# A change to a kernel

A Trainium2 kernel in raw Bass. Each change is traced through the code before it is run; then its result is given, and at the end why.

## The inputs

From the reference program:

~~~python
kernel_name = 'mk_cond_seq_d4_seqx_r4_7ec04a'
~~~

The reference program's inputs, by name, type and shape:

~~~text
x: float32 [4, 512, 256]
condB_gatescore: float32 [4]
itok_B_0_15: int32 [4]
itok_B_0_7: int32 [4]
itok_B_34_63: int32 [4]
fside_Bx16xSxS_0: float32 [4, 16, 512, 512]
mask_Bx1xSxS_bk0: bool [4, 1, 512, 512]
L0_cond_Wq: float32 [256, 256]
L0_cond_bq: float32 [256]
L0_cond_Wk: float32 [256, 256]
L0_cond_bk: float32 [256]
L0_cond_Wv: float32 [256, 256]
L0_cond_bv: float32 [256]
L0_cond_Wo: float32 [256, 256]
L0_cond_bo: float32 [256]
L0_cond_W1: float32 [256, 1024]
L0_cond_b1: float32 [1024]
L0_cond_W2: float32 [1024, 256]
L0_cond_b2: float32 [256]
L0_cond_gamma1: float32 [256]
L0_cond_beta1: float32 [256]
L0_cond_gamma2: float32 [256]
L0_cond_beta2: float32 [256]
L1_cond_down_W: float32 [64, 256]
L1_cond_down_b: float32 [64]
L1_cond_up_W: float32 [256, 64]
L1_cond_up_b: float32 [256]
L1_cond_expert_W: float32 [16, 64, 64]
L1_cond_expert_b: float32 [16, 64]
L1_cond_domain_emb: float32 [16, 64]
L1_cond_ln_gamma: float32 [256]
L1_cond_ln_beta: float32 [256]
L2_cond_Wi: float32 [8, 256, 1024]
L2_cond_bi: float32 [8, 1024]
L2_cond_Wo: float32 [8, 1024, 256]
L2_cond_bo: float32 [8, 256]
L2_cond_gamma: float32 [8, 256]
L2_cond_beta: float32 [8, 256]
L3_cond_W_ada: float32 [256, 512]
L3_cond_b_ada: float32 [512]
L3_cond_Wq: float32 [256, 256]
L3_cond_bq: float32 [256]
L3_cond_Wk: float32 [256, 256]
L3_cond_bk: float32 [256]
L3_cond_Wv: float32 [256, 256]
L3_cond_bv: float32 [256]
L3_cond_Wo: float32 [256, 256]
L3_cond_bo: float32 [256]
L3_cond_W1: float32 [256, 1024]
L3_cond_b1: float32 [1024]
L3_cond_W2: float32 [1024, 256]
L3_cond_b2: float32 [256]
L3_cond_g2: float32 [256]
L3_cond_beta2: float32 [256]
~~~

## The kernel

This version passes the check below. Parts that the changes do not touch are left out, as marked.

~~~python
from contextlib import ExitStack
import concourse.bass as bass
from concourse import mybir
P = 128
B, S, D, F = 4, 512, 256, 1024
H, DH = 16, 16
NT = S // P
ND = D // P
NF = F // P
A = 64
E16, E8 = 16, 8
GH = 4
NG = H // GH
HH = H // 2
UNITS = H * NT
QUADS = UNITS // GH
PT_RING = 8
BIAS_RING = 3
NEG = -1e30
PARTS_Q = 5
PARTS_K = 3
STACK = [(0, 2, 0, 0), (2, 3, 1, 0), (5, 3, 2, 0)]
ALU = mybir.AluOpType
ACT = mybir.ActivationFunctionType
AX_X = mybir.AxisListType.X
F32 = mybir.dt.float32
BF16 = mybir.dt.bfloat16
I32 = mybir.dt.int32
U8 = mybir.dt.uint8
TWO_PI = 6.283185307179586
PI_HI = 6.28125
PI_MID = round((TWO_PI - PI_HI) * 2 ** 23) / 2 ** 23
PI_LO = TWO_PI - PI_HI - PI_MID
PI_LIMIT = 3.1415925
ROUND = 12582912.0
RSQRT_MAGIC = 1597463007.0
ATTENTIONS = [(0, 0), (1, 0), (0, 1), (1, 1), (2, 0), (3, 0), (2, 1), (3, 1)]
ATT = {sl: a for a, sl in enumerate(ATTENTIONS)}
ALL_UNITS = UNITS * len(ATTENTIONS)
BIASED = {a: n for n, a in enumerate(a for a, (_, l) in enumerate(ATTENTIONS) if l == 1)}
TURN_LAG = 2
ACT_LAG = 3
VEC_LAG = 3
SUM_AT = 9
VALUES_AT = 7 + 2
SPREAD_AT = 13
SPREAD_COPY_AT = 14
NORM_AT = 15
OUT_AT = NORM_AT - 2 * GH + 1
EVENTS = []
def at(tick, engine, step, *args):
    EVENTS.append((tick, engine, step, args))
def plan_norm(t, s, k):
    at(t, "v", "stats", s, k)
    at(t + 1, "v", "rsqrt", s, k)
    at(t + 1, "v", "apply", s, k)
    if k in (3, 4, 5):
        at(t + 1, "v", "apply_late", s, k)
def plan_turn(t, s, k):
    at(t, "pe", "turn_tokens", s, k)
    at(t + 1, "v", "feature_half", s, k)
    at(t + 1, "a", "feature_half", s, k)
def plan_qkv(t, s, l):
    at(t, "pe", "qk", s, l, 0)
    at(t, "pe", "qk", s, l, 1)
    at(t + 3, "pe", "qk", s, l, 2)
    at(t + 3, "pe", "qk", s, l, 3)
    for i in range(4):
        u = t + 1 + 3 * (i // 2)
        at(u, "a", "hi", s, l, i)
        at(u + 1, "v", "rest", s, l, i)
        at(u + 1, "a", "mid", s, l, i)
        at(u + 2, "v", "lo", s, l, i)
    at(t + 4, "pe", "v", s, l, 0)
    at(t + 6, "pe", "v", s, l, 1)
    at(t + 5, "v", "v", s, l, 0)
    at(t + 7, "v", "v", s, l, 1)
def plan_ffn(t, s, f):
    for j, dt in enumerate((0, 0, 1, 2, 2, 3, 4, 4)):
        at(t + dt, "pe", "hidden", s, f, j)
        at(t + dt + 1, "a", "gelu", s, f, j)
    for i in range(NT):
        at(t + 6 + i, "pe", "ff_out", s, f, i)
    at(t + 8, "v", "ff_add", s, f, 0)
    at(t + 10, "v", "ff_add", s, f, 1)
def plan_out(t, s, l):
    for i in range(2):
        at(t + i, "pe", "project", s, l, i)
        at(t + i + 1, "v", "residual", s, l, i)
def plan_d1(t, s):
    plan_norm(t, s, 0)
    plan_turn(t + 2, s, 0)
    plan_qkv(t + 4, s, 0)
def plan_d2(t, s):
    plan_out(t, s, 0)
    plan_norm(t + 2, s, 1)
    at(t + 3, "p", "res_l0", s)
    plan_turn(t + 4, s, 1)
    plan_ffn(t + 6, s, 0)
    t += 17
    at(t, "pe", "turn_expert", s)
    plan_turn(t, s, 2)
    at(t + 1, "v", "expert", s)
    at(t + 2, "pe", "down", s)
    at(t + 2, "a", "down", s)
    at(t + 3, "pe", "expert", s)
    at(t + 3, "a", "expert", s)
    at(t + 4, "pe", "up", s)
    at(t + 4, "v", "up_add", s)
    plan_norm(t + 5, s, 3)
    t += 7
    plan_turn(t, s, 3)
    at(t + 1, "p", "res_l2", s)
    plan_ffn(t + 2, s, 1)
    t += 13
    plan_norm(t, s, 4)
    plan_norm(t + 2, s, 5)
    plan_turn(t + 4, s, 4)
    plan_qkv(t + 6, s, 1)
def plan_d3(t, s):
    plan_out(t, s, 1)
    plan_norm(t + 2, s, 6)
    at(t + 3, "p", "res_l3", s)
    plan_turn(t + 4, s, 5)
    plan_ffn(t + 6, s, 2)
    at(t + 17, "a", "store", s)
D1_LEN = 12
_t = lambda a: UNITS * a
plan_d1(-D1_LEN, 0)
at(0, "v", "setup_angles")
at(0, "a", "setup_sin")
plan_d1(4, 1)
at(20, "v", "setup_silu")
at(21, "pe", "setup")
at(22, "v", "setup_weights")
plan_d2(_t(1) + OUT_AT, 0)
plan_d2(_t(2) + OUT_AT, 1)
plan_d3(_t(3) + OUT_AT, 0)
plan_d1(_t(3) + OUT_AT + 18, 2)
plan_d3(_t(4) + OUT_AT, 1)
plan_d1(_t(4) + OUT_AT + 18, 3)
plan_d2(_t(5) + OUT_AT, 2)
plan_d2(_t(6) + OUT_AT, 3)
plan_d3(_t(7) + OUT_AT, 2)
plan_d3(_t(8) + OUT_AT, 3)
LAST = max(e[0] for e in EVENTS)
FIRST = min(e[0] for e in EVENTS)
def dense_steps(engine):
    steps = {}
    for t, e, step, args in EVENTS:
        if e == engine:
            steps.setdefault(t, []).append((step, args))
    return steps
def order(engine, step, key):
    found = sorted(((t, n, key(args)) for n, (t, e, st, args) in enumerate(EVENTS) if e == engine and st == step),
                   key=lambda x: x[:2])
    out = {}
    for _, _, k in found:
        out.setdefault(k, len(out))
    return out
TURN = order("pe", "turn_tokens", lambda a: a)
FFN = order("pe", "hidden", lambda a: a[:2])
QKV = order("pe", "qk", lambda a: a[:2])
OUTP = order("pe", "project", lambda a: a[:2])
D2 = order("pe", "down", lambda a: a[0])
D3 = order("a", "store", lambda a: a[0])
assert QKV == ATT and OUTP == ATT
LOADS_A = 12
LOADS_B = 9 + 2 * 7 + 6 + 3 + 4 + 1
PAR = 8
BIAS_TILES = QUADS * len(BIASED)
def build(nc, T, out):
    with ExitStack() as ctx:
        def sb(name, shape, dt=F32):
            return ctx.enter_context(nc.sbuf_tensor(name, shape, dt))
        def sem(name):
            return ctx.enter_context(nc.semaphore(name))
# ... lines 178 to 203 left out
        xy = [sb(f"xy{i}", [P, NT, D]) for i in range(2)]
# ... lines 205 to 207 left out
        parts = [sb(f"parts{i}", [P, 3, S], BF16) for i in range(2)]
# ... lines 209 to 226 left out
        stats = sb("stats", [P, NT, 6])
        mv = sb("mv", [P, NT, 2])
# ... lines 229 to 238 left out
        q_dram = nc.dram_tensor("q_parts", (H, PARTS_Q, DH, S), BF16).ap()
        k_dram = nc.dram_tensor("k_parts", (H, PARTS_K, DH, S), BF16).ap()
        ada_dram = nc.dram_tensor("ada_rows", (B, 2 * D), F32).ap()
        bank = [ctx.enter_context(nc.psum_tensor(f"bank{i}", [P, S], F32)) for i in range(8)]
        score_bank, turn_bank, ctx_bank, dense_bank = bank[0:2], bank[2:4], bank[4], bank[5:8]
# ... lines 244 to 268 left out
        lo_done = sem("lo_done")
        parts_out = [sem(f"parts_out{i}") for i in range(4)]
# ... lines 271 to 286 left out
        g_done = sem("g_done")
# ... lines 288 to 290 left out
        ad_psum = sem("ad_psum")
        ad_act = sem("ad_act")
        ad_wt = sem("ad_wt")
        vec = sem("vec")
# ... lines 295 to 297 left out
        def unit(U):
            a, u = divmod(U, UNITS)
            l = ATTENTIONS[a][1]
            g, t, j = u // (NT * GH), u // GH % NT, u % GH
            return a, l, g, t, j, GH * g + j, (t + 1) * P if l == 0 else S
        def bias_tile(U):
            return BIASED[U // UNITS] * QUADS + U % UNITS // GH
        def prob_of(U):
            _, l, _, _, j, _, n = unit(U)
            return prob[:, U % 3, 0:n] if l == 0 else bias[:, bias_tile(U) % BIAS_RING, j, :]
        def res_count(s, layer):
            name, n = {0: ("res_l0", 2), 2: ("res_l2", 1), 3: ("res_l3", 1)}[layer]
            total = 0
            for _, _, step, args in sorted((t, i, st, a) for i, (t, e, st, a) in enumerate(EVENTS)
                                           if e == "p" and st.startswith("res")):
                total += 2 if step == "res_l0" else 1
                if step == name and args[0] == s:
                    return total
        def load_bias(eng, n):
            a = [x for x in BIASED if BIASED[x] == n // QUADS][0]
            g, t = divmod(n % QUADS, NT)
            src = T["fside_Bx16xSxS_0"][ATTENTIONS[a][0], g * GH:(g + 1) * GH, t * P:(t + 1) * P, :]
            eng.dma_start(bias[:, n % BIAS_RING, :, :], src.rearrange("h p k -> p h k")).then_inc(bias_in[n % BIAS_RING], 16)
        @block.sync
        def _(sp):
            sp.dma_start(xy[0][:], T["x"][0].rearrange("(t p) d -> p t d", p=P)).then_inc(x_in[0], 16)
            sp.dma_start(norm_w[0][:, 0:2], T["L0_cond_gamma1"].rearrange("(c p) -> p c", p=P)).then_inc(load_a, 16)
            sp.dma_start(norm_w[0][:, 2:4], T["L0_cond_beta1"].rearrange("(c p) -> p c", p=P)).then_inc(load_a, 16)
# ... lines 326 to 329 left out
                sp.dma_start(bqk[0][:, 2 * c + 1:2 * c + 2], T["L0_cond_bk"][c * P:(c + 1) * P].unsqueeze(1)).then_inc(load_a, 16)
            sp.dma_start(wv[0][:], T["L0_cond_Wv"].rearrange("(c p) n -> p c n", p=P)).then_inc(load_a, 16)
            sp.dma_start(bv[0][:], T["L0_cond_bv"].partition_broadcast(P)).then_inc(load_a, 16)
            sp.dma_start(idx[:, 0:B], T["itok_B_0_15"].unsqueeze(0)).then_inc(load_a, 16)
            sp.dma_start(idx[:, B:2 * B], T["itok_B_0_7"].unsqueeze(0)).then_inc(load_a, 16)
            sp.dma_start(xy[1][:], T["x"][1].rearrange("(t p) d -> p t d", p=P)).then_inc(x_in[1], 16)
            def weights(n, w1_src, w2_src):
                if n:
                    sp.wait_ge(f1_psum, NF * n)
                sp.dma_start(w1[:], w1_src.rearrange("(c p) n -> p c n", p=P)).then_inc(w1_in, 16)
                if n:
                    sp.wait_ge(f2_psum, 2 * n)
                sp.dma_start(w2[:], w2_src.rearrange("(c p) n -> p c n", p=P)).then_inc(w2_in, 16)
            def stacks(s, l):
                a = ATT[s, l]
                for i in range(4):
                    c, is_k = i // 2, i % 2
                    hs = slice(c * HH, (c + 1) * HH)
                    if a:
                        sp.wait_ge(stack_in[c], 96 * a)
                    sp.wait_ge(lo_done, 4 * a + i + 1)
                    dram, n = (k_dram, PARTS_K) if is_k else (q_dram, PARTS_Q)
                    for j in range(n):
                        sp.dma_start(dram[hs, j].rearrange("h d t -> h (d t)"),
                                     parts[i % 2][:, j % 3, :]).then_inc(parts_out[i], 16)
                for c in range(2):
                    hs = slice(c * HH, (c + 1) * HH)
                    sp.wait_ge(parts_out[2 * c], 16 * PARTS_Q * (a + 1))
                    sp.wait_ge(parts_out[2 * c + 1], 16 * PARTS_K * (a + 1))
                    if a:
                        sp.wait_ge(s_psum, UNITS * (a - 1) + UNITS // 2 * (c + 1))
                    for r, k, q0, k0 in STACK:
                        rows = slice(r * DH, (r + k) * DH)
                        sp.dma_start(qs[rows, hs, :],
                                     q_dram[hs, q0:q0 + k].rearrange("h p d t -> (p d) h t")).then_inc(stack_in[c], 16)
                        sp.dma_start(ks[rows, hs, :],
                                     k_dram[hs, k0:k0 + k].rearrange("h p d t -> (p d) h t")).then_inc(stack_in[c], 16)
            def next_input(s):
                sp.wait_ge(wo_done, 2 * ATT[s - 2, 1] + 2)
                sp.dma_start(xy[s % 2][:], T["x"][s].rearrange("(t p) d -> p t d", p=P)).then_inc(x_in[s], 16)
            def block_2(s):
                if D2[s]:
                    last = [x for x in D2 if D2[x] == D2[s] - 1][0]
                    sp.wait_ge(hT_a, TURN[last, 4] + 1)
                    sp.wait_ge(hT_v, TURN[last, 4] + 1)
# ... lines 375 to 379 left out
                sp.dma_start(b1[1][:], T["L2_cond_bi"][bass.ds(e8, 1)].rearrange("a (j p) -> p (a j)", p=P)).then_inc(par_in, 16)
                for j, name in enumerate(["L2_cond_bo", "L2_cond_gamma", "L2_cond_beta"]):
                    sp.dma_start(l2row[:, j, :], T[name][bass.ds(e8, 1)].rearrange("a d -> (a d)").partition_broadcast(P)).then_inc(par_in, 16)
                if not D2[s]:
                    sp.wait_ge(ada_out, 16)
                sp.dma_start(ada[:], ada_dram[s].partition_broadcast(P)).then_inc(par_in, 16)
                if D2[s]:
                    sp.wait_ge(mask_neg, NT * D2[s])
                sp.dma_start(maskraw[:], T["mask_Bx1xSxS_bk0"][s, 0].rearrange("(t p) k -> p t k", p=P)).then_inc(mask_in, 16)
                weights(FFN[s, 1], T["L2_cond_Wi"][bass.ds(e8, 1)].rearrange("a d f -> (a d) f"),
                        T["L2_cond_Wo"][bass.ds(e8, 1)].rearrange("a d f -> (a d) f"))
            def layer_0(s):
                weights(FFN[s, 0], T["L0_cond_W1"], T["L0_cond_W2"])
            def layer_3(s):
                weights(FFN[s, 2], T["L3_cond_W1"], T["L3_cond_W2"])
# ... lines 395 to 420 left out
        def _(pool):
            n_const = [0]
            def const(ins):
                n_const[0] += 1
                ins.then_inc(consts, 1)
                pool.wait_ge(consts, n_const[0])
# ... lines 427 to 432 left out
            def late(dst, src):
                pool.dma_start(dst, src).then_inc(load_b, 16)
# ... lines 435 to 475 left out
            pool.wait_ge(setup_p, 1)
            pool.tensor_scalar(wq[1][:], wq[1][:], 0.25, None, ALU.mult).then_inc(setup_p, 1)
            pool.wait_ge(setup_p, 2)
            pool.tensor_scalar(bqk[1][:, 0:4:2], bqk[1][:, 0:4:2], 0.25, None, ALU.mult).then_inc(setup_p, 1)
            pool.wait_ge(setup_p, 3)
            pool.wait_ge(setup_v, SETUP_ADA)
            pool.dma_start(ada_dram, ada4).then_inc(ada_out, 16)
            pooled = [0]
            def res(ins):
                pooled[0] += 1
                ins.then_inc(res_pool, 1)
                pool.wait_ge(res_pool, pooled[0])
            def res_l0(s):
                pool.wait_ge(tok, NT * TURN[s, 1] + NT)
                res(pool.tensor_tensor(x1[:], x1[:], xy[s % 2][:], ALU.subtract))
                res(pool.tensor_tensor(x1[:], x1[:], b2[0][:].unsqueeze(1).broadcast_to([P, NT, D]), ALU.add))
            def res_l2(s):
                pool.wait_ge(par_in, 16 * PAR * (D2[s] + 1))
                pool.wait_ge(t_psum, TURN[s, 3] + 1)
                res(pool.tensor_tensor(xy[s % 2][:], xy[s % 2][:], l2row[:, 0:1, :].broadcast_to([P, NT, D]), ALU.add))
            def res_l3(s):
                pool.wait_ge(tok, NT * TURN[s, 5] + NT)
                res(pool.tensor_tensor(x1[:], x1[:], b2[1][:].unsqueeze(1).broadcast_to([P, NT, D]), ALU.add))
            neg = [0]
            def mask_term(s, t):
                pool.wait_ge(mask_in, 16 * (D2[s] + 1))
                neg[0] += 1
                pool.tensor_scalar(negmask[:, t, :], maskraw[:, t, :], NEG, None, ALU.mult).then_inc(mask_neg, 1)
                pool.wait_ge(mask_neg, neg[0])
            def mask_quad(n):
                pool.wait_ge(bias_in[n % BIAS_RING], 16 * (n // BIAS_RING + 1))
                b_n = bias[:, n % BIAS_RING, :, :]
                pool.tensor_tensor(b_n, b_n, negmask[:, n % NT:n % NT + 1, :].broadcast_to([P, GH, S]),
                                   ALU.add).then_inc(masked, 1)
                pool.wait_ge(masked, n + 1)
            steps, do = dense_steps("p"), {"res_l0": res_l0, "res_l2": res_l2, "res_l3": res_l3}
            for U in range(FIRST, LAST + 1):
                V = U + MASK_AHEAD
# ... lines 514 to 521 left out
        def _(act):
            def exponentials(U):
                a, l, g, t, j, hd, n = unit(U)
                u = U % UNITS
                act.wait_ge(max_done, U + 1)
                if l == 0:
                    if U >= 3:
                        act.wait_ge(pt_psum, U - 2)
                    act.activation(prob_of(U), score_bank[U % 2][:, 0:n], ACT.Exp, bias=mrow[:, a % 2, u:u + 1],
                                   accum_out=rsum[:, a % 2, u:u + 1]).then_inc(p_done, 1)
                else:
                    act.activation(prob_of(U), prob_of(U), ACT.Exp, scale=-1.0, bias=mrow[:, a % 2, u:u + 1],
                                   accum_out=rsum[:, a % 2, u:u + 1]).then_inc(p_done, 1)
            def copy(U):
                a, l, g, t, j, hd, n = unit(U)
                act.wait_ge(pt_psum, U + 1)
                if U >= PT_RING:
                    act.wait_ge(ctx_psum, (U - PT_RING) // GH + 1)
                act.activation(pT[:, U % PT_RING, 0:n // P, :],
                               turn_bank[U % 2][:, 0:n].rearrange("p (k q) -> p k q", q=P),
                               ACT.Identity).then_inc(pt_a, 1)
                if U % GH == GH - 1 and a in BIASED and bias_tile(U) + BIAS_RING < BIAS_TILES:
                    load_bias(act, bias_tile(U) + BIAS_RING)
            def spread_copy(p):
                act.wait_ge(spread_psum, p + 1)
                if p:
                    act.wait_ge(ctx_norm, p)
                act.activation(spread[:], ctx_bank[:, 2 * P:4 * P], ACT.Identity).then_inc(spread_done, 1)
            def feature_half(s, k):
                act.wait_ge(t_psum, TURN[s, k] + 1)
                w = {0: 0, 1: 1, 5: 2}.get(k)
                if w is None:
                    act.activation(hT[:, 0, :], dense_bank[0][:], ACT.Identity).then_inc(hT_a, 1)
                else:
                    act.activation(hT[:, 0, :], dense_bank[0][:], ACT.Identity, scale=norm_w[w][:, 0:1],
                                   bias=norm_w[w][:, 2:3]).then_inc(hT_a, 1)
            def hi(s, l, i):
                a = ATT[s, l]
                act.wait_ge(qk_psum, 4 * a + i + 1)
                n = PARTS_K if i % 2 else PARTS_Q
                if i >= 2:
                    act.wait_ge(parts_out[i - 2], 16 * n * (a + 1))
                elif a:
                    act.wait_ge(parts_out[i + 2], 16 * n * a)
                act.activation(parts[i % 2][:, 0, :], dense_bank[QK_BANK[i]][:], ACT.Identity,
                               bias=bqk[l][:, i:i + 1]).then_inc(hi_done, 1)
            def mid(s, l, i):
                act.wait_ge(rest_done, 4 * ATT[s, l] + i + 1)
                act.activation(parts[i % 2][:, 1, :], rest[i % 2], ACT.Identity).then_inc(mid_done, 1)
            def gelu(s, f, j):
                n = FFN[s, f]
                if n == 0 and j == 0:
                    act.wait_ge(ada_out, 16)
                if f == 1 and j == 0:
                    act.wait_ge(par_in, 16 * PAR * (D2[s] + 1))
                act.wait_ge(f1_psum, NF * n + j + 1)
                act.activation(gT[:, j, :], dense_bank[FF_BANK[j]][:], ACT.Gelu_apprx_sigmoid if f == 2 else ACT.Gelu,
                               bias=b1[f][:, j:j + 1]).then_inc(g_done, 1)
            def down(s):
                act.wait_ge(ad_psum, 5 * D2[s] + 2)
                act.activation(aT, dense_bank[0][0:A, :], ACT.Gelu, bias=down_b[:]).then_inc(ad_act, 1)
            def expert(s):
                act.wait_ge(ad_psum, 5 * D2[s] + 3)
                act.wait_ge(ad_wt, 2 * D2[s] + 2)
                act.activation(eT[0:A, :], dense_bank[1][0:A, :], ACT.Identity, bias=exp_b[:, 2:3]).then_inc(ad_act, 1)
            def store(s):
                act.wait_ge(ff_done, 2 * FFN[s, 2] + 2)
                act.dma_start(out[s].rearrange("(t p) d -> p t d", p=P), x1[:]).then_inc(stored, 16)
            def setup_sin():
                act.wait_ge(setup_v, SETUP_ANGLES)
                act.activation(sin_t[:, 14:16, :], sin_t[:, 12:14, :], ACT.Sin).then_inc(setup_a, 1)
                act.wait_ge(setup_a, 1)
                act.activation(sin_t[:, 16:18, :], sin_t[:, 14:16, :], ACT.Exp, scale=-1.0).then_inc(setup_a, 1)
# ... lines 595 to 599 left out
            for U in range(FIRST, max(LAST + 1, ALL_UNITS + NORM_AT)):
                V = U - ACT_LAG
# ... lines 602 to 605 left out
                V = U - SPREAD_COPY_AT
# ... lines 607 to 615 left out
        def _(v):
            n_setup = [0]
            def step(ins):
                n_setup[0] += 1
                ins.then_inc(setup_v, 1)
                v.wait_ge(setup_v, n_setup[0])
            count = [0]
            def link(ins):
                count[0] += 1
                ins.then_inc(vec, 1)
                v.wait_ge(vec, count[0])
            r = lambda i: sin_t[:, i, :]
            def setup_scale():
                v.wait_ge(load_a, 16 * LOADS_A)
                step(v.tensor_scalar(wq[0][:], wq[0][:], 0.25, None, ALU.mult))
                step(v.tensor_scalar(bqk[0][:, 0:4:2], bqk[0][:, 0:4:2], 0.25, None, ALU.mult))
                assert n_setup[0] == SETUP_SCALE
            def setup_angles():
                v.wait_ge(setup_p, 1)
                step(v.tensor_scalar(r(2), r(0), 0.01, None, ALU.mult))
                step(v.scalar_tensor_tensor(out=r(3), in0=r(2), scalar=-64.0, in1=r(0), op0=ALU.mult, op1=ALU.add))
                step(v.scalar_tensor_tensor(out=r(4), in0=r(2), scalar=-32.0, in1=r(3), op0=ALU.mult, op1=ALU.add))
                step(v.scalar_tensor_tensor(out=r(5), in0=r(2), scalar=-4.0, in1=r(4), op0=ALU.mult, op1=ALU.add))
                step(v.scalar_tensor_tensor(out=r(1), in0=r(5), scalar=0.01, in1=r(2), op0=ALU.mult, op1=ALU.add))
                step(v.tensor_scalar(r(2), r(1), 4000.0, None, ALU.mult))
                step(v.tensor_scalar(r(3), r(2), freq, None, ALU.mult))
                for i, quarter in ((0, 0.0), (1, 0.25)):
                    step(v.tensor_scalar(r(4), r(3), 1.0 / TWO_PI, quarter, ALU.mult, ALU.add))
                    step(v.tensor_scalar(r(5), r(4), ROUND, None, ALU.add))
                    step(v.tensor_scalar(r(6), r(5), ROUND, None, ALU.subtract))
                    step(v.scalar_tensor_tensor(out=r(7), in0=r(6), scalar=-PI_HI, in1=r(3), op0=ALU.mult, op1=ALU.add))
                    step(v.scalar_tensor_tensor(out=r(8), in0=r(6), scalar=-PI_MID, in1=r(7), op0=ALU.mult, op1=ALU.add))
                    step(v.scalar_tensor_tensor(out=r(9), in0=r(6), scalar=-PI_LO, in1=r(8), op0=ALU.mult, op1=ALU.add))
                    step(v.tensor_scalar(r(10), r(9), quarter * TWO_PI, PI_LIMIT, ALU.add, ALU.min))
                    step(v.tensor_scalar(r(12 + i), r(10), -PI_LIMIT, None, ALU.max))
                assert n_setup[0] == SETUP_ANGLES
            def setup_silu():
                v.wait_ge(setup_a, 2)
                step(v.tensor_scalar(sin_t[:, 18:20, :], sin_t[:, 16:18, :], 1.0, None, ALU.add))
                step(v.reciprocal(sin_t[:, 20:22, :], sin_t[:, 18:20, :]))
                step(v.tensor_tensor(sin_t[:, 22:24, :], sin_t[:, 20:22, :], sin_t[:, 14:16, :], ALU.mult))
                assert n_setup[0] == SETUP_SILU
            def setup_weights():
                v.wait_ge(setup_t, 3)
                step(v.tensor_tensor(ada4, dense_bank[0][0:B, :], b_ada, ALU.add))
                step(v.tensor_scalar(ada4[:, 0:D], ada4[:, 0:D], 1.0, None, ALU.add))
                assert n_setup[0] == SETUP_ADA
                step(v.tensor_copy(down_t[:], dense_bank[1][:, 0:ND * A].rearrange("p (c a) -> p c a", a=A)))
                step(v.tensor_copy(up_t[0:A, :], dense_bank[2][0:A, 0:D]))
                assert n_setup[0] == SETUP_V
            def state(s, k):
                return x1 if k in (1, 6) else xy[s % 2]
            def stats_of(s, k):
                if k == 0:
                    v.wait_ge(x_in[s], 16)
                for t in range(NT):
                    count[0] += 1
                    v.bn_stats(stats[:, t, :], state(s, k)[:, t, :]).then_inc(vec, 1)
                v.wait_ge(vec, count[0])
                for t in range(NT):
                    count[0] += 1
                    v.bn_aggr(mv[:, t, :], stats[:, t, :]).then_inc(vec, 1)
                v.wait_ge(vec, count[0])
            def rsqrt(s, k):
                var, bits, guess, sq = nwt[:, 0, :], nwt[:, 1, :], rstd[:], nwt[:, 2, :]
                link(v.tensor_scalar(var, mv[:, :, 1], 1e-12 if k == 4 else 1e-5, None, ALU.add))
                link(v.tensor_scalar(bits.bitcast(I32), var.bitcast(I32), 1, None, ALU.logical_shift_right))
                link(v.tensor_scalar(guess.bitcast(I32), bits.bitcast(I32), -1.0, RSQRT_MAGIC, ALU.mult, ALU.add))
                for _ in range(3):
                    link(v.tensor_tensor(sq, guess, guess, ALU.mult))
                    link(v.scalar_tensor_tensor(out=bits, in0=sq, scalar=-0.5, in1=var, op0=ALU.mult, op1=ALU.mult))
                    link(v.scalar_tensor_tensor(out=guess, in0=bits, scalar=1.5, in1=guess, op0=ALU.add, op1=ALU.mult))
            def norm_rows(k):
                return {3: (ln1[:, 0, :], ln1[:, 1, :]), 4: (l2row[:, 1, :], l2row[:, 2, :]),
                        5: (ada[:, 0:D], ada[:, D:2 * D])}[k]
            def apply(s, k):
                if k in (0, 1, 6):
                    for t in range(NT):
                        v.tensor_scalar(h[:, t, :], state(s, k)[:, t, :], mv[:, t, 0:1], rstd[:, t:t + 1],
                                        ALU.subtract, ALU.mult).then_inc(tok, 1)
                else:
                    y = xy[s % 2]
                    if k == 4:
                        v.wait_ge(par_in, 16 * PAR * (D2[s] + 1))
                    for t in range(NT):
                        count[0] += 1
                        v.scalar_tensor_tensor(out=y[:, t, :], in0=y[:, t, :], scalar=mv[:, t, 0:1], in1=norm_rows(k)[0],
                                               op0=ALU.subtract, op1=ALU.mult).then_inc(vec, 1)
                    v.wait_ge(vec, count[0])
            def apply_late(s, k):
                y = xy[s % 2]
                for t in range(NT):
                    ins = v.scalar_tensor_tensor(out=y[:, t, :], in0=y[:, t, :], scalar=rstd[:, t:t + 1],
                                                 in1=norm_rows(k)[1], op0=ALU.mult, op1=ALU.add)
                    if k == 4:
                        count[0] += 1
                        ins.then_inc(vec, 1)
                    else:
                        ins.then_inc(tok, 1)
                if k == 4:
                    v.wait_ge(vec, count[0])
            def feature_half(s, k):
                v.wait_ge(t_psum, TURN[s, k] + 1)
                w = {0: 0, 1: 1, 5: 2}.get(k)
                if w is None:
                    v.tensor_copy(hT[:, 1, :], dense_bank[1][:]).then_inc(hT_v, 1)
                else:
                    v.tensor_scalar(hT[:, 1, :], dense_bank[1][:], norm_w[w][:, 1:2], norm_w[w][:, 3:4],
                                    ALU.mult, ALU.add).then_inc(hT_v, 1)
            def rest_of(s, l, i):
                v.wait_ge(hi_done, 4 * ATT[s, l] + i + 1)
                v.scalar_tensor_tensor(out=rest[i % 2], in0=dense_bank[QK_BANK[i]][:], scalar=bqk[l][:, i:i + 1],
                                       in1=parts[i % 2][:, 0, :], op0=ALU.add, op1=ALU.subtract).then_inc(rest_done, 1)
            def lo(s, l, i):
                v.wait_ge(mid_done, 4 * ATT[s, l] + i + 1)
                v.tensor_tensor(parts[i % 2][:, 2, :], rest[i % 2], parts[i % 2][:, 1, :],
                                ALU.subtract).then_inc(lo_done, 1)
            def values_out(s, l, i):
                a = ATT[s, l]
                if a < 2:
                    v.wait_ge(consts, CONSTS)
                v.wait_ge(v_psum, 2 * a + i + 1)
                for t in (2 * i, 2 * i + 1):
                    v.tensor_tensor(va[a % 2][:, t, :, 0:DH],
                                    dense_bank[V_BANK[i]][:, (t % 2) * D:(t % 2 + 1) * D].rearrange("p (h d) -> p h d", d=DH),
                                    bv[l][:].rearrange("p (h d) -> p h d", d=DH), ALU.add).then_inc(v_done, 1)
            def pairs(psum):
                return psum[:].rearrange("p (t d) -> p t d", d=D)
            def residual(s, l, i):
                if i == 0 and l == 0 and D3_BEFORE[s]:
                    v.wait_ge(stored, 16 * D3_BEFORE[s])
                if i == 0 and l == 1 and D3[s]:
                    v.wait_ge(stored, 16 * D3[s])
                v.wait_ge(wo_psum, 2 * ATT[s, l] + i + 1)
                tt = slice(2 * i, 2 * i + 2)
                link(v.tensor_tensor(x1[:, tt, :], pairs(dense_bank[i]), xy[s % 2][:, tt, :], ALU.add))
                v.tensor_tensor(x1[:, tt, :], x1[:, tt, :], bo[l][:].unsqueeze(1).broadcast_to([P, 2, D]),
                                ALU.add).then_inc(wo_done, 1)
                v.wait_ge(wo_done, 2 * ATT[s, l] + i + 1)
            def ff_add(s, f, i):
                n, tt = FFN[s, f], slice(2 * i, 2 * i + 2)
                if i == 0:
                    v.wait_ge(res_pool, res_count(s, (0, 2, 3)[f]))
                v.wait_ge(f2_psum, 2 * n + i + 1)
                psum = pairs(dense_bank[FF_OUT_BANK[i]])
                dst = xy[s % 2] if f == 1 else x1
                v.tensor_tensor(dst[:, tt, :], psum, dst[:, tt, :], ALU.add).then_inc(ff_done, 1)
                v.wait_ge(ff_done, 2 * n + i + 1)
                if f == 0:
                    for t in (2 * i, 2 * i + 1):
                        v.scalar_tensor_tensor(out=xy[s % 2][:, t, :], in0=x1[:, t, :], scalar=gate[:, s:s + 1],
                                               in1=xy[s % 2][:, t, :], op0=ALU.mult, op1=ALU.add).then_inc(tok, 1)
                        v.wait_ge(tok, NT * TURN[s, 2] + t + 1)
            def expert(s):
                v.wait_ge(ad_psum, 5 * D2[s] + 1)
                v.tensor_copy(exp_wt[:], dense_bank[2][0:A, 0:A]).then_inc(ad_wt, 1)
                v.wait_ge(par_in, 16 * PAR * (D2[s] + 1))
                v.tensor_tensor(exp_b[:, 2:3], exp_b[:, 0:1], exp_b[:, 1:2], ALU.add).then_inc(ad_wt, 1)
            def up_add(s):
                for i in range(2):
                    v.wait_ge(ad_psum, 5 * D2[s] + 4 + i)
                    tt = slice(2 * i, 2 * i + 2)
                    link(v.tensor_tensor(xy[s % 2][:, tt, :], pairs(dense_bank[UP_BANK[i]]), xy[s % 2][:, tt, :], ALU.add))
            def maxima(U):
                a, l, g, t, j, hd, n = unit(U)
                m = mrow[:, a % 2, U % UNITS:U % UNITS + 1]
                if l == 0:
                    v.wait_ge(s_psum, U + 1)
                    v.tensor_reduce(m, score_bank[U % 2][:, 0:n], AX_X, ALU.max, negate=True).then_inc(max_done, 1)
                else:
                    if j == 0:
                        v.wait_ge(masked, bias_tile(U) + 1)
                    v.wait_ge(s_psum, U + 1)
                    v.tensor_tensor_reduce(out=prob_of(U), in0=score_bank[U % 2][:], in1=prob_of(U), scale=-1.0,
                                           scalar=3e38, op0=ALU.add, op1=ALU.min, accum_out=m).then_inc(max_done, 1)
            def copy(U):
                a, l, g, t, j, hd, n = unit(U)
                v.wait_ge(pt_psum, U + 1)
                if U >= PT_RING:
                    v.wait_ge(ctx_psum, (U - PT_RING) // GH + 1)
                v.tensor_copy(pT[:, U % PT_RING, 0:n // P, :],
                              turn_bank[U % 2][:, 0:n].rearrange("p (k q) -> p k q", q=P)).then_inc(pt_v, 1)
            def invert(p):
                a, u = p // (QUADS // 2), p % (QUADS // 2) * 2 * GH
                v.wait_ge(p_done, 2 * GH * (p + 1))
                link(v.reciprocal(rinv[:], rsum[:, a % 2, u:u + 2 * GH]))
                if p:
                    v.wait_ge(spread_psum, p)
                v.tensor_copy(rwide[:].rearrange("p w (j r) -> p (w j) r", r=32),
                              rinv[:].unsqueeze(2).broadcast_to([P, 2 * GH, 32])).then_inc(inv_done, 1)
            def normalize(p):
                a, w = p // (QUADS // 2), p % (QUADS // 2) * 2
                g, t = divmod(w, NT)
                if w == 0 and a:
                    v.wait_ge(wo_psum, 2 * a)
                v.wait_ge(spread_done, p + 1)
                v.tensor_tensor(ctxn[:, g, t * P:(t + 2) * P], ctx_bank[:, 0:2 * P], spread[:], ALU.mult).then_inc(ctx_norm, 1)
            steps = dense_steps("v")
            do = {"stats": stats_of, "rsqrt": rsqrt, "apply": apply, "apply_late": apply_late,
                  "feature_half": feature_half, "rest": rest_of, "lo": lo, "v": values_out, "residual": residual,
                  "ff_add": ff_add, "expert": expert, "up_add": up_add, "setup_angles": setup_angles,
                  "setup_silu": setup_silu, "setup_weights": setup_weights}
            setup_scale()
            for U in range(FIRST, max(LAST + 1, ALL_UNITS + NORM_AT + 1)):
                V = U - VEC_LAG
                if 0 <= V < ALL_UNITS and V % 2 == 0:
                    copy(V)
                if 0 <= U < ALL_UNITS:
                    maxima(U)
                V = U - SUM_AT
                if 0 <= V < ALL_UNITS and V % (2 * GH) == 0:
                    invert(V // (2 * GH))
                V = U - NORM_AT
# ... lines 829 to 835 left out
        def _(pe):
            def dense_banks_free(upto):
                if upto["qkv"]:
                    pe.wait_ge(v_done, 4 * upto["qkv"])
                if upto["ffn"]:
                    pe.wait_ge(ff_done, 2 * upto["ffn"])
                if upto["out"]:
                    pe.wait_ge(wo_done, 2 * upto["out"])
                if upto["turn"]:
                    pe.wait_ge(hT_a, upto["turn"])
                    pe.wait_ge(hT_v, upto["turn"])
            issued = {"qkv": 0, "ffn": 0, "out": 0, "turn": 0}
            def turn_tokens(s, k):
                dense_banks_free(issued)
                src = h if k in (0, 1, 5) else xy[s % 2]
                for t in range(NT):
                    pe.wait_ge(tok, NT * TURN[s, k] + t + 1)
                    for c in range(ND):
                        mm = pe.transpose(dense_bank[c][:, t * P:(t + 1) * P], src[:, t, c * P:(c + 1) * P], ident[:])
                mm.then_inc(t_psum, 1)
                issued["turn"] += 1
            def hT_ready(s, k):
                pe.wait_ge(hT_a, TURN[s, k] + 1)
                pe.wait_ge(hT_v, TURN[s, k] + 1)
            def qk(s, l, i):
                if i == 0:
                    hT_ready(s, 0 if l == 0 else 4)
                if l == 1 and i == 0:
                    pe.wait_ge(setup_p, 3)
                if i == 3:
                    pe.wait_ge(rest_done, 4 * ATT[s, l] + 1)
                w, c0 = (wk[l] if i % 2 else wq[l]), (i // 2) * P
                for c in range(ND):
                    mm = pe.matmul(dense_bank[QK_BANK[i]][:], w[:, c, c0:c0 + P], hT[:, c, :], start=c == 0, stop=c == ND - 1)
                mm.then_inc(qk_psum, 1)
            def v_rows(s, l, i):
                pe.wait_ge(rest_done, 4 * ATT[s, l] + i + 2)
                for t in (2 * i, 2 * i + 1):
                    for c in range(ND):
                        mm = pe.matmul(dense_bank[V_BANK[i]][:, (t % 2) * D:(t % 2 + 1) * D], hT[:, c, t * P:(t + 1) * P],
                                       wv[l][:, c, :], start=c == 0, stop=c == ND - 1)
                mm.then_inc(v_psum, 1)
                if i == 1:
                    issued["qkv"] += 1
            def project(s, l, i):
                if i == 0:
                    dense_banks_free(issued)
                    pe.wait_ge(ctx_norm, QUADS // 2 * (ATT[s, l] + 1))
                for t in (2 * i, 2 * i + 1):
                    for g in range(NG):
                        mm = pe.matmul(dense_bank[i][:, (t % 2) * D:(t % 2 + 1) * D], ctxn[:, g, t * P:(t + 1) * P],
                                       wo[l][:, g, :], start=g == 0, stop=g == NG - 1)
                mm.then_inc(wo_psum, 1)
                if i == 1:
                    issued["out"] += 1
            def hidden(s, f, j):
                n = FFN[s, f]
                if j == 0:
                    hT_ready(s, (1, 3, 5)[f])
                    pe.wait_ge(w1_in, 16 * (n + 1))
                if j >= 3:
                    pe.wait_ge(g_done, NF * n + j - 2)
                for c in range(ND):
                    mm = pe.matmul(dense_bank[FF_BANK[j]][:], w1[:, c, j * P:(j + 1) * P], hT[:, c, :],
                                   start=c == 0, stop=c == ND - 1)
                mm.then_inc(f1_psum, 1)
            def ff_out(s, f, t):
                n = FFN[s, f]
                if t == 0:
                    pe.wait_ge(g_done, NF * (n + 1))
                    pe.wait_ge(w2_in, 16 * (n + 1))
                for j in range(NF):
                    mm = pe.matmul(dense_bank[FF_OUT_BANK[t // 2]][:, (t % 2) * D:(t % 2 + 1) * D],
                                   gT[:, j, t * P:(t + 1) * P], w2[:, j, :], start=j == 0, stop=j == NF - 1)
                if t % 2:
                    mm.then_inc(f2_psum, 1)
                if t == NT - 1:
                    issued["ffn"] += 1
            def turn_expert(s):
                pe.wait_ge(par_in, 16 * PAR * (D2[s] + 1))
                pe.wait_ge(ff_done, 2 * FFN[s, 0] + 2)
                pe.transpose(dense_bank[2][0:A, 0:A], exp_w[:], ident[0:A, 0:A]).then_inc(ad_psum, 1)
            def down(s):
                hT_ready(s, 2)
                if not D2[s]:
                    pe.wait_ge(setup_v, SETUP_V)
                for c in range(ND):
                    mm = pe.matmul(dense_bank[0][0:A, :], down_t[:, c, :], hT[:, c, :], start=c == 0, stop=c == ND - 1)
                mm.then_inc(ad_psum, 1)
            def expert(s):
                pe.wait_ge(ad_act, 2 * D2[s] + 1)
                pe.wait_ge(ad_wt, 2 * D2[s] + 1)
                pe.matmul(dense_bank[1][0:A, :], exp_wt[:], aT, start=True, stop=True).then_inc(ad_psum, 1)
            def up(s):
                pe.wait_ge(ad_act, 2 * D2[s] + 2)
                for t in range(NT):
                    mm = pe.matmul(dense_bank[UP_BANK[t // 2]][:, (t % 2) * D:(t % 2 + 1) * D], eT[:, t * P:(t + 1) * P],
                                   up_t[:], start=True, stop=True)
                    if t % 2:
                        mm.then_inc(ad_psum, 1)
            def setup():
                dense_banks_free(issued)
# ... lines 938 to 948 left out
            def scores(U):
                a, l, g, t, j, hd, n = unit(U)
                if U % (UNITS // 2) == 0:
                    pe.wait_ge(stack_in[hd // HH], 96 * (a + 1))
                if U >= 2:
                    pe.wait_ge(p_done if unit(U - 2)[1] == 0 else max_done, U - 1)
                mm = pe.matmul(score_bank[U % 2][:, 0:n], qs[:, hd, t * P:(t + 1) * P], ks[:, hd, 0:n],
                               start=True, stop=l == 1)
                if l == 0:
                    mm = pe.matmul(score_bank[U % 2][:, n - P:n], identb[:], causal[:], start=False, stop=True)
                mm.then_inc(s_psum, 1)
            def copied(U):
                pe.wait_ge(pt_v, (U + 1) // 2)
                if U // 2:
                    pe.wait_ge(pt_a, U // 2)
            def turn(U):
                a, l, g, t, j, hd, n = unit(U)
                pe.wait_ge(p_done, U + 1)
                if U >= 2:
                    copied(U - 1)
                for k in range(n // P):
                    mm = pe.transpose(turn_bank[U % 2][:, k * P:(k + 1) * P], prob_of(U)[:, k * P:(k + 1) * P], ident[:])
                mm.then_inc(pt_psum, 1)
            def values(w):
                a, l, g, t, _, _, n = unit(GH * w)
                copied(GH * (w + 1))
                if w % QUADS == 0:
                    pe.wait_ge(v_done, 4 * (a + 1))
                if w % 2 == 0 and w:
                    pe.wait_ge(ctx_norm, w // 2)
                for k in range(n // P):
                    for j in range(GH):
                        mm = pe.matmul(ctx_bank[32 * j:32 * (j + 1), w % 2 * P:(w % 2 + 1) * P], va[a % 2][:, k, GH * g + j, :],
                                       pT[:, (GH * w + j) % PT_RING, k, :], start=k == 0, stop=k == n // P - 1)
                mm.then_inc(ctx_psum, 1)
            def spread_sums(p):
                pe.wait_ge(inv_done, p + 1)
                if p:
                    pe.wait_ge(spread_done, p)
                for w in range(2):
                    mm = pe.transpose(ctx_bank[:, (2 + w) * P:(3 + w) * P], rwide[:, w, :], ident[:])
                mm.then_inc(spread_psum, 1)
# ... lines 991 to 996 left out
            for U in range(FIRST, max(LAST + 1, ALL_UNITS + NORM_AT + 1)):
# ... lines 998 to 1001 left out
                V = U - TURN_LAG
                if 0 <= V < ALL_UNITS:
                    turn(V)
                V = U - VALUES_AT
                if 0 <= V < ALL_UNITS and V % GH == 0:
                    values(V // GH)
                V = U - SPREAD_AT
# ... lines 1009 to 1012 left out
QK_BANK = (2, 0, 1, 2)
V_BANK = (0, 1)
FF_BANK = (2, 0, 1, 2, 0, 1, 2, 0)
FF_OUT_BANK = (1, 2)
UP_BANK = (2, 0)
MASK_AHEAD = 4
CONST_WO = 4
CONSTS = CONST_WO + 7
SETUP_SCALE = 2
SETUP_ANGLES = SETUP_SCALE + 5 + 2 + 2 * 8
SETUP_SILU = SETUP_ANGLES + 3
SETUP_ADA = SETUP_SILU + 2
SETUP_V = SETUP_ADA + 2
D3_BEFORE = {s: sum(1 for x in D3 if D3[x] < len(D3) and OUTP[x, 1] < OUTP[s, 0]) for s in range(B)}
_NAMES = ["x", "condB_gatescore", "itok_B_0_15", "itok_B_0_7", "itok_B_34_63", "fside_Bx16xSxS_0", "mask_Bx1xSxS_bk0"]
# ... lines 1028 to 1031 left out
def kernel(**inputs):
# ... lines 1033 to 1041 left out
    T = {n: nc.dram_tensor("in_" + n, a.shape, mybir.dt.from_np(a.dtype), kind="ExternalInput").ap()
         for n, a in arrays.items()}
    out = nc.dram_tensor("out_0", (B, S, D), F32, kind="ExternalOutput").ap()
# ... lines 1045 to 1048 left out
~~~

## The check

Each version is built for the chip and then run in the instruction-level simulator with its race detector on. The run must end, and the outputs must be finite and agree with the reference within bounds. A version can fail by a data race, a semaphore race, a deadlock, NaN or inf, wrong values, a read of memory that it has not written, or a refusal by the build. The simulator fills memory that was never written with NaN and refuses most reads of bytes that still belong to an earlier tile.

## Change 1, to the kernel above

~~~diff
--- before.py
+++ after.py
@@ -51,11 +51,17 @@
 def at(tick, engine, step, *args):
     EVENTS.append((tick, engine, step, args))
 def plan_norm(t, s, k):
-    at(t, "v", "stats", s, k)
-    at(t + 1, "v", "rsqrt", s, k)
-    at(t + 1, "v", "apply", s, k)
+    at(t, "v", "stats", s, k, 1)
+    at(t + 1, "v", "rsqrt", s, k, 0)
+    at(t + 2, "v", "rsqrt", s, k, 1)
     if k in (3, 4, 5):
-        at(t + 1, "v", "apply_late", s, k)
+        at(t + 1, "v", "apply", s, k, 0)
+        at(t + 2, "v", "apply", s, k, 1)
+        at(t + 3, "v", "apply_late", s, k, 0)
+        at(t + 3 + (k == 4), "v", "apply_late", s, k, 1)
+    else:
+        at(t + 3, "v", "apply", s, k, 0)
+        at(t + 3, "v", "apply", s, k, 1)
 def plan_turn(t, s, k):
     at(t, "pe", "turn_tokens", s, k)
     at(t + 1, "v", "feature_half", s, k)
@@ -75,29 +81,33 @@
     at(t + 6, "pe", "v", s, l, 1)
     at(t + 5, "v", "v", s, l, 0)
     at(t + 7, "v", "v", s, l, 1)
-def plan_ffn(t, s, f):
-    for j, dt in enumerate((0, 0, 1, 2, 2, 3, 4, 4)):
+def plan_ffn(t, s, f, k):
+    for j, (dt, da) in enumerate(zip((0, 0, 1, 2, 2, 4, 4, 4), (1, 1, 3, 3, 3, 5, 5, 5))):
         at(t + dt, "pe", "hidden", s, f, j)
-        at(t + dt + 1, "a", "gelu", s, f, j)
+        at(t + da, "a", "gelu", s, f, j)
     for i in range(NT):
         at(t + 6 + i, "pe", "ff_out", s, f, i)
     at(t + 8, "v", "ff_add", s, f, 0)
+    if k is not None:
+        at(t + 8, "v", "stats", s, k, 0)
     at(t + 10, "v", "ff_add", s, f, 1)
-def plan_out(t, s, l):
+def plan_out(t, s, l, k):
     for i in range(2):
         at(t + i, "pe", "project", s, l, i)
         at(t + i + 1, "v", "residual", s, l, i)
+    at(t + 1, "v", "stats", s, k, 0)
 def plan_d1(t, s):
-    plan_norm(t, s, 0)
-    plan_turn(t + 2, s, 0)
-    plan_qkv(t + 4, s, 0)
+    at(t, "v", "stats", s, 0, 0)
+    plan_norm(t + 1, s, 0)
+    plan_turn(t + 5, s, 0)
+    plan_qkv(t + 7, s, 0)
 def plan_d2(t, s):
-    plan_out(t, s, 0)
+    plan_out(t, s, 0, 1)
     plan_norm(t + 2, s, 1)
-    at(t + 3, "p", "res_l0", s)
-    plan_turn(t + 4, s, 1)
-    plan_ffn(t + 6, s, 0)
-    t += 17
+    at(t + 5, "p", "res_l0", s)
+    plan_turn(t + 6, s, 1)
+    plan_ffn(t + 8, s, 0, None)
+    t += 19
     at(t, "pe", "turn_expert", s)
     plan_turn(t, s, 2)
     at(t + 1, "v", "expert", s)
@@ -106,25 +116,28 @@
     at(t + 3, "pe", "expert", s)
     at(t + 3, "a", "expert", s)
     at(t + 4, "pe", "up", s)
-    at(t + 4, "v", "up_add", s)
+    at(t + 4, "v", "up_add", s, 0)
+    at(t + 4, "v", "stats", s, 3, 0)
+    at(t + 5, "v", "up_add", s, 1)
     plan_norm(t + 5, s, 3)
-    t += 7
+    t += 9
     plan_turn(t, s, 3)
     at(t + 1, "p", "res_l2", s)
-    plan_ffn(t + 2, s, 1)
-    t += 13
+    plan_ffn(t + 2, s, 1, 4)
+    t += 12
     plan_norm(t, s, 4)
-    plan_norm(t + 2, s, 5)
-    plan_turn(t + 4, s, 4)
-    plan_qkv(t + 6, s, 1)
+    at(t + 3, "v", "stats", s, 5, 0)
+    plan_norm(t + 4, s, 5)
+    plan_turn(t + 8, s, 4)
+    plan_qkv(t + 10, s, 1)
 def plan_d3(t, s):
-    plan_out(t, s, 1)
+    plan_out(t, s, 1, 6)
     plan_norm(t + 2, s, 6)
-    at(t + 3, "p", "res_l3", s)
-    plan_turn(t + 4, s, 5)
-    plan_ffn(t + 6, s, 2)
-    at(t + 17, "a", "store", s)
-D1_LEN = 12
+    at(t + 5, "p", "res_l3", s)
+    plan_turn(t + 6, s, 5)
+    plan_ffn(t + 8, s, 2, None)
+    at(t + 19, "a", "store", s)
+D1_LEN = 15
 _t = lambda a: UNITS * a
 plan_d1(-D1_LEN, 0)
 at(0, "v", "setup_angles")
@@ -136,9 +149,9 @@
 plan_d2(_t(1) + OUT_AT, 0)
 plan_d2(_t(2) + OUT_AT, 1)
 plan_d3(_t(3) + OUT_AT, 0)
-plan_d1(_t(3) + OUT_AT + 18, 2)
+plan_d1(_t(3) + OUT_AT + 20, 2)
 plan_d3(_t(4) + OUT_AT, 1)
-plan_d1(_t(4) + OUT_AT + 18, 3)
+plan_d1(_t(4) + OUT_AT + 20, 3)
 plan_d2(_t(5) + OUT_AT, 2)
 plan_d2(_t(6) + OUT_AT, 3)
 plan_d3(_t(7) + OUT_AT, 2)
@@ -342,18 +355,16 @@
                 sp.dma_start(w2[:], w2_src.rearrange("(c p) n -> p c n", p=P)).then_inc(w2_in, 16)
             def stacks(s, l):
                 a = ATT[s, l]
-                for i in range(4):
-                    c, is_k = i // 2, i % 2
+                for c in range(2):
                     hs = slice(c * HH, (c + 1) * HH)
                     if a:
                         sp.wait_ge(stack_in[c], 96 * a)
-                    sp.wait_ge(lo_done, 4 * a + i + 1)
-                    dram, n = (k_dram, PARTS_K) if is_k else (q_dram, PARTS_Q)
-                    for j in range(n):
-                        sp.dma_start(dram[hs, j].rearrange("h d t -> h (d t)"),
-                                     parts[i % 2][:, j % 3, :]).then_inc(parts_out[i], 16)
-                for c in range(2):
-                    hs = slice(c * HH, (c + 1) * HH)
+                    for i in (2 * c, 2 * c + 1):
+                        sp.wait_ge(lo_done, 4 * a + i + 1)
+                        dram, n = (k_dram, PARTS_K) if i % 2 else (q_dram, PARTS_Q)
+                        for j in range(n):
+                            sp.dma_start(dram[hs, j].rearrange("h d t -> h (d t)"),
+                                         parts[i % 2][:, j % 3, :]).then_inc(parts_out[i], 16)
                     sp.wait_ge(parts_out[2 * c], 16 * PARTS_Q * (a + 1))
                     sp.wait_ge(parts_out[2 * c + 1], 16 * PARTS_K * (a + 1))
                     if a:
@@ -665,46 +676,47 @@
                 assert n_setup[0] == SETUP_V
             def state(s, k):
                 return x1 if k in (1, 6) else xy[s % 2]
-            def stats_of(s, k):
+            def stats_of(s, k, i):
                 if k == 0:
                     v.wait_ge(x_in[s], 16)
-                for t in range(NT):
+                for t in (2 * i, 2 * i + 1):
                     count[0] += 1
                     v.bn_stats(stats[:, t, :], state(s, k)[:, t, :]).then_inc(vec, 1)
-                v.wait_ge(vec, count[0])
-                for t in range(NT):
-                    count[0] += 1
-                    v.bn_aggr(mv[:, t, :], stats[:, t, :]).then_inc(vec, 1)
-                v.wait_ge(vec, count[0])
-            def rsqrt(s, k):
+            def rsqrt(s, k, i):
                 var, bits, guess, sq = nwt[:, 0, :], nwt[:, 1, :], rstd[:], nwt[:, 2, :]
-                link(v.tensor_scalar(var, mv[:, :, 1], 1e-12 if k == 4 else 1e-5, None, ALU.add))
-                link(v.tensor_scalar(bits.bitcast(I32), var.bitcast(I32), 1, None, ALU.logical_shift_right))
-                link(v.tensor_scalar(guess.bitcast(I32), bits.bitcast(I32), -1.0, RSQRT_MAGIC, ALU.mult, ALU.add))
-                for _ in range(3):
+                if i == 0:
+                    v.wait_ge(vec, count[0])
+                    for t in range(NT):
+                        count[0] += 1
+                        v.bn_aggr(mv[:, t, :], stats[:, t, :]).then_inc(vec, 1)
+                    v.wait_ge(vec, count[0])
+                    link(v.tensor_scalar(var, mv[:, :, 1], 1e-12 if k == 4 else 1e-5, None, ALU.add))
+                    link(v.tensor_scalar(bits.bitcast(I32), var.bitcast(I32), 1, None, ALU.logical_shift_right))
+                    link(v.tensor_scalar(guess.bitcast(I32), bits.bitcast(I32), -1.0, RSQRT_MAGIC, ALU.mult, ALU.add))
+                for _ in range(1 + i):
                     link(v.tensor_tensor(sq, guess, guess, ALU.mult))
                     link(v.scalar_tensor_tensor(out=bits, in0=sq, scalar=-0.5, in1=var, op0=ALU.mult, op1=ALU.mult))
                     link(v.scalar_tensor_tensor(out=guess, in0=bits, scalar=1.5, in1=guess, op0=ALU.add, op1=ALU.mult))
             def norm_rows(k):
                 return {3: (ln1[:, 0, :], ln1[:, 1, :]), 4: (l2row[:, 1, :], l2row[:, 2, :]),
                         5: (ada[:, 0:D], ada[:, D:2 * D])}[k]
-            def apply(s, k):
+            def apply(s, k, i):
                 if k in (0, 1, 6):
-                    for t in range(NT):
+                    for t in (2 * i, 2 * i + 1):
                         v.tensor_scalar(h[:, t, :], state(s, k)[:, t, :], mv[:, t, 0:1], rstd[:, t:t + 1],
                                         ALU.subtract, ALU.mult).then_inc(tok, 1)
                 else:
                     y = xy[s % 2]
                     if k == 4:
                         v.wait_ge(par_in, 16 * PAR * (D2[s] + 1))
-                    for t in range(NT):
+                    for t in (2 * i, 2 * i + 1):
                         count[0] += 1
                         v.scalar_tensor_tensor(out=y[:, t, :], in0=y[:, t, :], scalar=mv[:, t, 0:1], in1=norm_rows(k)[0],
                                                op0=ALU.subtract, op1=ALU.mult).then_inc(vec, 1)
-                    v.wait_ge(vec, count[0])
-            def apply_late(s, k):
+            def apply_late(s, k, i):
                 y = xy[s % 2]
-                for t in range(NT):
+                v.wait_ge(vec, count[0])
+                for t in (2 * i, 2 * i + 1):
                     ins = v.scalar_tensor_tensor(out=y[:, t, :], in0=y[:, t, :], scalar=rstd[:, t:t + 1],
                                                  in1=norm_rows(k)[1], op0=ALU.mult, op1=ALU.add)
                     if k == 4:
@@ -771,11 +783,10 @@
                 v.tensor_copy(exp_wt[:], dense_bank[2][0:A, 0:A]).then_inc(ad_wt, 1)
                 v.wait_ge(par_in, 16 * PAR * (D2[s] + 1))
                 v.tensor_tensor(exp_b[:, 2:3], exp_b[:, 0:1], exp_b[:, 1:2], ALU.add).then_inc(ad_wt, 1)
-            def up_add(s):
-                for i in range(2):
-                    v.wait_ge(ad_psum, 5 * D2[s] + 4 + i)
-                    tt = slice(2 * i, 2 * i + 2)
-                    link(v.tensor_tensor(xy[s % 2][:, tt, :], pairs(dense_bank[UP_BANK[i]]), xy[s % 2][:, tt, :], ALU.add))
+            def up_add(s, i):
+                v.wait_ge(ad_psum, 5 * D2[s] + 4 + i)
+                tt = slice(2 * i, 2 * i + 2)
+                link(v.tensor_tensor(xy[s % 2][:, tt, :], pairs(dense_bank[UP_BANK[i]]), xy[s % 2][:, tt, :], ALU.add))
             def maxima(U):
                 a, l, g, t, j, hd, n = unit(U)
                 m = mrow[:, a % 2, U % UNITS:U % UNITS + 1]
@@ -902,9 +913,10 @@
             def ff_out(s, f, t):
                 n = FFN[s, f]
                 if t == 0:
-                    pe.wait_ge(g_done, NF * (n + 1))
                     pe.wait_ge(w2_in, 16 * (n + 1))
                 for j in range(NF):
+                    if t == 0 and j in (0, 6, 7):
+                        pe.wait_ge(g_done, NF * n + max(6, j + 1))
                     mm = pe.matmul(dense_bank[FF_OUT_BANK[t // 2]][:, (t % 2) * D:(t % 2 + 1) * D],
                                    gT[:, j, t * P:(t + 1) * P], w2[:, j, :], start=j == 0, stop=j == NF - 1)
                 if t % 2:
~~~

### Trace

1. The hunks, in order.
- `plan_norm`: splits stats, rsqrt, apply and apply_late into halves over ticks t..t+4; touches `stats`, `mv`, `nwt`, `rstd`, `h`, `xy`, `vec`, `tok`.
- `plan_ffn`, `plan_out`: new ticks for hidden and gelu (dense banks 0-2, `gT`, `g_done`), and an early `stats` half.
- `plan_d1/d2/d3`, `D1_LEN`: lengthened overall; `up_add` split.
- `_t(3)+OUT_AT+20`, `_t(4)+OUT_AT+20`: d1(2) and d1(3) start later.
- `stacks`: per half c, parts go to DRAM and are then stacked; `parts_out`, `stack_in`, `lo_done`, `s_psum`.
- `stats_of`, `rsqrt`, `apply`, `apply_late`, `up_add`: half index; `vec` waits moved.
- `ff_out`: the `g_done` wait is staged as 6, 7, 8.

2. Ticks. UNITS=64 and OUT_AT=15-8+1=8. d2 length: 19+9+12=40 to norm 4, norm 5 at +44, turn 4 at +48, qkv at +50, last vector `v` at +57. d1(0): -15..-1. d1(1): 4, turn 9, qkv 11, last v 18, before setup at 20-22. d2(0): 72..129. d2(1): 136..193. d3(0): 200, store 219. d1(2): 220..234. d3(1): 264..283. d1(3): 284..298. d2(2): 328..385. d2(3): 392..449. d3(2) at 456, d3(3) at 520..539. Do two plans overlap and share `stats` or `hT`? None do.

3. Norm halves for k=1. `residual` 0 at t+1 ends with `v.wait_ge(wo_done, ...)`, then `stats` half 0 reads x1 tiles 0,1. At t+2 `residual` 1 comes first in EVENTS, then `stats` half 1. `rsqrt` i=0 at t+3 does `v.wait_ge(vec, count[0])` before `bn_aggr` reads all four tiles. That closes the write-then-read on `stats`, which matters because the Trainium skill says the Vector drain does not make a same-engine read-after-write safe. Newton rounds are `range(1 + i)`: 1+2=3, as before, and `nwt` and `rstd` have no other user between the two ticks. `apply` at t+5, turn at t+6.

4. k=3. With T the turn_expert tick: up_add 0 at T+4 (a `link`, so waited), stats 0 on tiles 0,1, up_add 1 at T+5, stats 1. rsqrt 0 and apply 0 at T+6: is `mv` complete? The wait after `bn_aggr` stands in rsqrt 0. Apply overwrites y after its statistics were read. rsqrt 1 and apply 1 at T+7; both late halves at T+8; turn 3 at T+9. `apply` lost its trailing wait, but `apply_late` opens with `v.wait_ge(vec, count[0])`, which counts both halves.

5. k=4 into k=5, at base t: stats 1 at t, rsqrt 0 at t+1, rsqrt 1 at t+2, late 0 at t+3, late 1 at t+4. Stats(5,0) at t+3 reads tiles 0,1 just written by late 0. Is that waited? The retained end of `apply_late`, `if k == 4: v.wait_ge(vec, count[0])`, does it. Stats(5,1) at t+4 follows late 1 in EVENTS. Does rsqrt(5,0) overwrite `rstd` under late 1? It sits at t+5, after the same wait. The k=4 half 0 at FFN tick +8 follows ff_add 0, which waits on `ff_done`; half 1 falls on the same tick as ff_add 1 and after it in EVENTS.

6. Reuse of `mv`, `rstd` and `h` across plans. The last readers inc `tok`; `turn_tokens` waits on it and incs `t_psum`, and vector `feature_half` waits on that before any later norm. h for d1(2) is written at 224, after the feature half at 207. Ordered.

7. tok order. Halves 0 then 1 give tiles 0..3 in order, and TURN is rebuilt from ticks. ff_add f=0 incs tok at d2 +16 and +18, before the turn at +19, and no other step incs tok between. `res_l0` at +5 waits for all four toks of the apply at +5, then changes x1; ff_add waits on `res_pool`. While the pool waits, vector `maxima` at that tick needs masks issued MASK_AHEAD=4 ticks earlier, so no cycle appears.

8. FFN pairing. Hidden ticks 0,0,1,2,2,4,4,4; gelu ticks 1,1,3,3,3,5,5,5. Hidden j waits `NF * n + j - 2`, which is gelu j-3. j=3 (PE tick 2) needs gelu 0 (tick 1); j=4 needs gelu 1 (tick 1); j=5 (tick 4) needs gelu 2 (tick 3); j=6 needs gelu 3; j=7 needs gelu 4 (tick 3). Each need lies at an earlier tick. Gelu 3 and 4 at tick 3 need hidden from tick 2. No cycle. Banks 2,0,1,2,0,1,2,0 are freed by exactly those gelus.

9. `ff_out`, t=0. j=0 waits 8n+6, so gelus 0..5 are finished: bank 1 (hidden 2 and 5) is free and gT 0..5 written. Gelu 6 may still read bank 2 and gelu 7 bank 0 while PE writes bank 1: different banks, so no collision. j=6 waits 8n+7 and j=7 waits 8n+8. Bank 2 is written only from t=2, after 8n+8. t=1 starts its group when t=0's group in bank 1 is complete, so clearing the bits harms nothing.

10. `up_add` banks. `turn_tokens` for k=3 writes bank 0, read by up_add 1; it waits for toks that come after that `link`. Closed.

11. `stacks`. For c=0 the parts i=0,1 go out, then `parts_out[0] >= 80(a+1)`, `parts_out[1] >= 48(a+1)`, then `s_psum >= 64(a-1)+32`, and 6 DMAs give 96. The DRAM half is rewritten only after `stack_in[c] >= 96a`, which is full completion of its earlier reads. c=1 touches other heads in DRAM, qs and ks. Can holding back i=2,3 deadlock? `hi` i=2 needs only `parts_out[0]`, sent before the s_psum wait. `hi` i=0 of a+1 needs `parts_out[2]` of a. For a=1, parts 2,3 leave after s_psum 32, and the next hi is at tick 123. For a=3: after 160, next hi at 228. For a=4: after 224, next at 292. For a=5: after 288, next at 379. All earlier.

12. The tight start: a=2 scores begin at tick 128, while lo(2,3) is at vector tick 122+6=128, possibly behind `maxima(128)`, which needs `scores(128)`. Under the old order, with every part before any stack, this would be a cycle. Now stack_in[0] needs `lo_done` only up to 4a+2, from vector tick 125, and s_psum 96. Heads 8..15 are first read at 160. The split of `stacks` is what makes the longer plan safe. a=3, 6 and 7 (qkv at 186, 378, 442 against 192, 384, 448) keep the same six-tick margin. The `v_done` needed by `values` at 137 comes at 129.

13. Partly left out: the SP order of calls, block_2's middle and the dispatch loops. In `stacks`, the last wait (c=1, s_psum 64a) is as before, so SP is not released later than before by that wait. `res_count` and `dense_steps` take the added arguments unharmed, and every changed step matches its new signature.

14. Weighing: no fault was met. The riskiest new access is stats(5,0) reading tiles that late 0 has just written, closed by the `if k == 4` wait; the riskiest order is scores(128) against lo(2,3), closed by the per-half stacking. The remaining doubt is in the unprinted SP order. The forecast is a pass.

Verdict before the run: it passes the check (chance of passing: 88 in 100).

### Result

The version passed the check.

## Why change 1 passed

A near version deadlocked:

~~~text
DeadlockException: Deadlock detected!
simulate(): machine quiescent with 14 timeline(s) still parked — deadlock:
  Core 0: PE waits for SP, SP waits for DVE, DVE waits for PE.
  Core 0: PE is stuck at I-9426 (EventSemaphore, just before kernel.py:969): stack_in0 (Sem135) is 192 and must be >= 288. SP I-229 (DMACopy, kernel.py:376) would add 16, but comes 10 instructions after I-216, where SP is stuck; 35 more instructions would add to it.
  Core 0: SP is stuck at I-216 (DMACopy, kernel.py:366): lo_done (Sem130) is 10 and must be >= 11. DVE I-4739 (TensorTensor, kernel.py:745) would add 1, but comes 2 instructions after I-4737, where DVE is stuck; 21 more instructions would add to it.
[cut]
~~~

From that version to this one:

~~~diff
--- before.py
+++ after.py
@@ -356,16 +356,14 @@
             def stacks(s, l):
                 a = ATT[s, l]
-                for i in range(4):
-                    c, is_k = i // 2, i % 2
+                for c in range(2):
                     hs = slice(c * HH, (c + 1) * HH)
                     if a:
                         sp.wait_ge(stack_in[c], 96 * a)
-                    sp.wait_ge(lo_done, 4 * a + i + 1)
-                    dram, n = (k_dram, PARTS_K) if is_k else (q_dram, PARTS_Q)
-                    for j in range(n):
-                        sp.dma_start(dram[hs, j].rearrange("h d t -> h (d t)"),
-                                     parts[i % 2][:, j % 3, :]).then_inc(parts_out[i], 16)
-                for c in range(2):
-                    hs = slice(c * HH, (c + 1) * HH)
+                    for i in (2 * c, 2 * c + 1):
+                        sp.wait_ge(lo_done, 4 * a + i + 1)
+                        dram, n = (k_dram, PARTS_K) if i % 2 else (q_dram, PARTS_Q)
+                        for j in range(n):
+                            sp.dma_start(dram[hs, j].rearrange("h d t -> h (d t)"),
+                                         parts[i % 2][:, j % 3, :]).then_inc(parts_out[i], 16)
                     sp.wait_ge(parts_out[2 * c], 16 * PARTS_Q * (a + 1))
                     sp.wait_ge(parts_out[2 * c + 1], 16 * PARTS_K * (a + 1))
~~~

The first of the tightest places is the start of attention 2; attentions 3, 6 and 7 have the same margin. The new plan puts `plan_qkv` of d2(0) at tick 72 + 50 = 122, so `lo` for i=2 and 3 falls on tick 128, the tick of `maxima(128)`.

`scores(128)` waits for `stack_in[0]` >= 96 * 3 = 288. In the near version `stacks` sent all four parts before any stack. The message shows that loop: PE at `stack_in0` 192 of 288, SP at `lo_done` 10 of 11 (4 * 2 + 2 + 1, so i=2), and DVE waiting for PE two instructions before the increment. The DVE instruction is not named; it is likely `maxima(128)`, which waits for `s_psum` >= 129.

In this version the `for c in range(2)` loop encloses `for i in (2 * c, 2 * c + 1)`. Half 0 therefore needs `lo_done` only up to 10, reached by the `lo` steps of tick 125, beside `stack_in[0]` >= 192, its `parts_out` counts and `s_psum` >= 96. Heads 0 to 7 are loaded before `lo` of i=2. Half 1 is first read by `scores(160)`.

Holding back parts 2 and 3 is safe: `hi` of i=2 and 3 needs `parts_out[0]` and `parts_out[1]`, sent earlier. `hi` of i=0 and 1 of the next attention needs `parts_out[2]` and `parts_out[3]`, and it is planned after the `s_psum` count for which half 0 waits. The rule, that an engine parked on a wait runs nothing behind it, comes from the message and the code. The pass is the simulator's; chip behaviour was not run.

The trace in hindsight. The forecast was right. Step 12 decided it: it placed `lo` of i=2 and 3 at tick 128 against `scores(128)` and said the old order "would be a cycle"; the near version's message shows that cycle.

Step 6 is false in "The last readers inc `tok`": for k=3, 4 and 5 the last readers of `mv` are in `apply` and increment `vec`, and for k=4 `apply_late`, the last reader of `rstd`, does too. The waits on `vec` in `apply_late` cover both, so the reuse is still ordered.

Steps 7 and 13 rested on left-out lines, the pool's mask dispatch and the SP call order. Step 12 relied on the left-out dispatch of dense steps. The pass settles those doubts for the simulator only.

To carry over. When a longer schedule moves producer steps onto the tick where their consumer starts, trace each in-order queue between them and check that the first consumer's wait needs no producer step queued behind an instruction that waits for that consumer.
